# Re-ordering the batch pipeline on the tensor, scalar and vector queues, with the shared-expert `up` split into pieces and `e_y` re-based to zero

A Trainium2 kernel in raw Bass, reviewed for correctness before it was run.

## The reference

~~~python
import numpy as np
import jax
import jax.numpy as jnp
def _softmax(x, axis=-1):
    return jax.nn.softmax(x, axis=axis)
def _gelu(x):
    return jax.nn.gelu(x, approximate=True)
def _silu(x):
    return jax.nn.silu(x)
def _sigmoid(x):
    return jax.nn.sigmoid(x)
def _layernorm(x, axis=-1, eps=1e-05):
    m = jnp.mean(x, axis=axis, keepdims=True)
    v = jnp.var(x, axis=axis, keepdims=True)
    return (x - m) / jnp.sqrt(v + eps)
def _scatter_add(tgt, idx, src, axis=0):
    return tgt.at[idx].add(src)
def _segment_sum(src, seg, n):
    return jax.ops.segment_sum(src, seg, n)
kernel_name = 'mk_flamingo_gated_d1_seqx_r4_1da69b'
def setup_inputs(seed: int=0):
    np.random.seed(seed)
    _w = jnp.asarray
    def _rec_inputs():
        import jax
        import jax.numpy as jnp
        _rk = jax.random.key(seed)
        x = -7.109e-05 + 0.9999 * jax.random.normal(jax.random.fold_in(_rk, 1), (4, 512, 512), jnp.float32)
        _lenS = 512 - jax.random.randint(jax.random.fold_in(_rk, 7), (4,), 0, max(1, 512 // 4) + 1, jnp.int32)
        _lenS2 = 512 - jax.random.randint(jax.random.fold_in(_rk, 8), (4,), 0, max(1, 512 // 4) + 1, jnp.int32)
        _ctx_512P = jax.random.normal(jax.random.fold_in(_rk, 11), (4, 16, 128), jnp.float32)
        _ctx_512c = jax.random.dirichlet(jax.random.fold_in(_rk, 511), 0.3 * jnp.ones((16,), jnp.float32), (4, 512))
        _ctx_512t = jnp.einsum('bsk,bkd->bsd', _ctx_512c, _ctx_512P)
        _ctx_512t = _ctx_512t * jax.lax.rsqrt(jnp.mean(jnp.square(_ctx_512t)) + 1e-12) * 0.953939
        ctx_512 = 2.81802e-05 + 1.00001 * (_ctx_512t + 0.3 * jax.random.normal(jax.random.fold_in(_rk, 611), (4, 512, 128), jnp.float32))
        _g = jax.random.normal(jax.random.fold_in(_rk, 9001), (2, 1), jnp.float32)
        _g = jnp.sign(_g) * jnp.maximum(jnp.abs(_g), 1.0) + (_g == 0) * 1.0
        g_xattn = _g[0]
        g_ffn = _g[1]
        return (x, ctx_512, g_xattn, g_ffn)
    x, ctx_512, g_xattn, g_ffn = _rec_inputs()
    def _L0_xattn_setup():
        import jax, jax.numpy as jnp
        import numpy as np
        EPS = 1e-06
        IMAGE_DIMS = 512
        key = jax.random.key(seed)
        k1, k2, k3 = jax.random.split(key, 3)
        B, I, J, D = (16, 512, 512, 128)
        p = jax.random.normal(k1, (B, I, J), dtype=jnp.float32)
        k_v = jax.random.normal(k2, (B, J, D), dtype=jnp.float32)
        W_k = jax.random.normal(k3, (D, D), dtype=jnp.float32) * (1.0 / np.sqrt(D))
        b_k = jnp.zeros((D,), dtype=jnp.float32)
        ln_gamma = jnp.ones((J,), dtype=jnp.float32)
        ln_beta = jnp.zeros((J,), dtype=jnp.float32)
        return {'p': p, 'k_v': k_v, 'W_k': W_k, 'b_k': b_k, 'ln_gamma': ln_gamma, 'ln_beta': ln_beta}
    _L0_xattn_all = _L0_xattn_setup()
    _L0_xattn_in = {k: v for k, v in _L0_xattn_all.items() if k in ('W_k', 'b_k', 'ln_gamma', 'ln_beta')}
    del _L0_xattn_all
    def _L0_ffn_setup():
        import jax, jax.numpy as jnp
        import numpy as np
        TOP_K = 2
        CAPACITY_FACTOR = 1.0
        def _ffn(x, w1, w2):
            h = x @ w1
            x1, x2 = jnp.split(h, 2, axis=-1)
            return x1 * jax.nn.silu(x2) @ w2
        key = jax.random.key(seed)
        ks = jax.random.split(key, 6)
        B, S, D, F, E_r, E_s = (4, 512, 512, 256, 7, 1)
        sc_in = 1.0 / np.sqrt(D)
        sc_mid = 1.0 / np.sqrt(F)
        return {'x': jax.random.normal(ks[0], (B, S, D), dtype=jnp.float32), 'gate_w': jax.random.normal(ks[1], (D, E_r), dtype=jnp.float32) * sc_in, 'expert_bias': jnp.zeros((E_r,), dtype=jnp.float32), 'shared_w1': jax.random.normal(ks[2], (E_s, D, 2 * F), dtype=jnp.float32) * sc_in, 'shared_w2': jax.random.normal(ks[3], (E_s, F, D), dtype=jnp.float32) * sc_mid, 'routed_w1': jax.random.normal(ks[4], (E_r, D, 2 * F), dtype=jnp.float32) * sc_in, 'routed_w2': jax.random.normal(ks[5], (E_r, F, D), dtype=jnp.float32) * sc_mid}
    _L0_ffn_all = _L0_ffn_setup()
    _L0_ffn_in = {k: v for k, v in _L0_ffn_all.items() if k in ('gate_w', 'expert_bias', 'shared_w1', 'shared_w2', 'routed_w1', 'routed_w2')}
    del _L0_ffn_all
    return {'x': x, 'ctx_512': ctx_512, 'g_xattn': g_xattn, 'g_ffn': g_ffn, 'L0_xattn_W_k': _L0_xattn_in['W_k'], 'L0_xattn_b_k': _L0_xattn_in['b_k'], 'L0_xattn_ln_gamma': _L0_xattn_in['ln_gamma'], 'L0_xattn_ln_beta': _L0_xattn_in['ln_beta'], 'L0_ffn_gate_w': _L0_ffn_in['gate_w'], 'L0_ffn_expert_bias': _L0_ffn_in['expert_bias'], 'L0_ffn_shared_w1': _L0_ffn_in['shared_w1'], 'L0_ffn_shared_w2': _L0_ffn_in['shared_w2'], 'L0_ffn_routed_w1': _L0_ffn_in['routed_w1'], 'L0_ffn_routed_w2': _L0_ffn_in['routed_w2']}
def reference(x, ctx_512, g_xattn, g_ffn, L0_xattn_W_k, L0_xattn_b_k, L0_xattn_ln_gamma, L0_xattn_ln_beta, L0_ffn_gate_w, L0_ffn_expert_bias, L0_ffn_shared_w1, L0_ffn_shared_w2, L0_ffn_routed_w1, L0_ffn_routed_w2):
    import jax
    import jax.numpy as jnp
    def _L0_xattn_ref(p, k_v, W_k, b_k, ln_gamma, ln_beta):
        import jax, jax.numpy as jnp
        import numpy as np
        EPS = 1e-06
        IMAGE_DIMS = 512
        kv = k_v @ W_k.T + b_k
        out = jnp.einsum('bij,bjd->bid', p, kv)
        scale = IMAGE_DIMS ** (-0.5)
        sim = jnp.einsum('bid,bjd->bij', out, kv) * scale
        mu = jnp.mean(sim, axis=-1, keepdims=True)
        var = jnp.var(sim, axis=-1, keepdims=True)
        sim = (sim - mu) * jax.lax.rsqrt(var + EPS) * ln_gamma + ln_beta
        attn = jax.nn.softmax(sim, axis=-1)
        return attn
    def _L0_ffn_ref(x, gate_w, expert_bias, shared_w1, shared_w2, routed_w1, routed_w2):
        import jax, jax.numpy as jnp
        import numpy as np
        TOP_K = 2
        CAPACITY_FACTOR = 1.0
        def _ffn(x, w1, w2):
            h = x @ w1
            x1, x2 = jnp.split(h, 2, axis=-1)
            return x1 * jax.nn.silu(x2) @ w2
        B, S, D = x.shape
        E_r = gate_w.shape[1]
        T = B * S
        capacity = max(1, int(CAPACITY_FACTOR * T / E_r))
        flat_x = x.reshape(T, D)
        shared_sum = jax.vmap(_ffn, in_axes=(None, 0, 0))(flat_x, shared_w1, shared_w2).sum(0)
        gate_logits = flat_x @ gate_w + expert_bias
        aff = jax.nn.sigmoid(gate_logits)
        _, topk_idx = jax.lax.top_k(aff, TOP_K)
        mask = (topk_idx[:, :, None] == jnp.arange(E_r)[None, None, :]).any(axis=1)
        score = jnp.where(mask, aff, -1.0).T
        _, sel_idx = jax.lax.top_k(score, capacity)
        kept = jnp.take_along_axis(mask.T, sel_idx, axis=1)
        w = jnp.where(kept, jnp.take_along_axis(aff.T, sel_idx, axis=1), 0.0)
        inp = flat_x[sel_idx]
        out = jax.vmap(_ffn)(inp, routed_w1, routed_w2)
        routed_sum = jnp.zeros_like(flat_x).at[sel_idx].add(out * w[:, :, None])
        return (shared_sum + routed_sum).reshape(B, S, D)
    x = x + jnp.tanh(g_xattn[0]) * _L0_xattn_ref(_layernorm(x, axis=-1), ctx_512, L0_xattn_W_k, L0_xattn_b_k, L0_xattn_ln_gamma, L0_xattn_ln_beta)
    x = x + jnp.tanh(g_ffn[0]) * _L0_ffn_ref(_layernorm(x, axis=-1), L0_ffn_gate_w, L0_ffn_expert_bias, L0_ffn_shared_w1, L0_ffn_shared_w2, L0_ffn_routed_w1, L0_ffn_routed_w2)
    return x
_drawn_inputs = setup_inputs
def setup_inputs(seed=0):
    import zlib
    import numpy as np
    out = dict(_drawn_inputs(seed))
    spreads = {'L0_xattn_b_k': (0.0, 2.0),
     'L0_xattn_ln_gamma': (1.0, 0.6),
     'L0_xattn_ln_beta': (0.0, 2.0),
     'L0_ffn_expert_bias': (0.0, 0.1)}
    factors = {'L0_xattn_W_k': 4.323}
    for name, (base, spread) in spreads.items():
        noise = np.random.default_rng([zlib.crc32(name.encode()), seed]).standard_normal(out[name].shape)
        drawn = base * np.exp(spread * noise) if base else spread * noise
        out[name] = jnp.asarray(drawn.astype(out[name].dtype))
    for name, factor in factors.items():
        out[name] = (out[name] * factor).astype(out[name].dtype)
    return out
~~~

## The kernel before

This version passed the check below.

Parts that the change does not touch are left out, as marked.

~~~python
from contextlib import ExitStack
import numpy as np
import concourse.bass as bass
from concourse import mybir
F32 = mybir.dt.float32
F32R = mybir.dt.float32r
BF16 = mybir.dt.bfloat16
I32 = mybir.dt.int32
U32 = mybir.dt.uint32
U8 = mybir.dt.uint8
ALU = mybir.AluOpType
ACT = mybir.ActivationFunctionType
AX = mybir.AxisListType
P = 128
NB = 4
S = 512
D = 512
C = 128
T = NB * S
TT = S // P
NT = T // P
KD = D // P
F = 256
E = 7
CAP = T // E
GE = -(-CAP // P)
GSZ = [min(P, CAP - g * P) for g in range(GE)]
SIM_SCALE2 = 512.0
EPS_SIM = 1e-6
EPS_LN = 1e-5
LEVELS = 4
NIBBLE = 16
CAND = NIBBLE - 1
ROUNDS = 2 * LEVELS
W1N, W2N = KD, 2
NV = 5
def build(nc, x, ctx_in, g_x, g_f, W_k, b_k, gamma, beta, gate_w, ebias, sw1, sw2, rw1, rw2, out):
    with ExitStack() as stack:
        def alloc(where, name, shape, dt=F32):
            return where.enter_context(nc.sbuf_tensor(name, shape, dt))
        def sb(name, shape, dt=F32):
            return alloc(stack, name, shape, dt)
        def pair(where, name, shape):
            return [alloc(where, f"{name}_{part}", shape, F32R) for part in ("hi", "lo")]
        def sem(name):
            return stack.enter_context(nc.semaphore(name))
        bank = [stack.enter_context(nc.psum_tensor(f"bank{i}", [P, 512], F32)) for i in range(8)]
        h_dram = nc.dram_tensor("h_rows", [T, D], F32, kind="Internal").ap()
        ident = sb("ident", [P, P])
        later = sb("later", [P, P], BF16)
        ones = sb("ones", [P, P], BF16)
        minus = sb("minus", [P, P], BF16)
# ... lines 53 to 58 left out
        w2_raw = sb("w2_raw", [P, 2, D])
        w1s = pair(stack, "w1s", [P, KD, 2 * F])
        w2s = pair(stack, "w2s", [P, 2, D])
        w1r = [pair(stack, "w1r0", [P, KD, 2 * F])]
        w2r = [pair(stack, "w2r0", [P, 2, D])]
        xs = sb("xs", [P, NT, D])
        hT = pair(stack, "hT", [P, KD, S])
        th = sb("th", [P, 2, S])
        gf = sb("gf", [P, 2, S])
# ... lines 68 to 130 left out
        with ExitStack() as early:
# ... lines 132 to 144 left out
            gw_raw = alloc(early, "gw_raw", [P, KD, P])
            gw = pair(early, "gw", [P, KD, P])
            zT = alloc(early, "zT", [P, S])
        with ExitStack() as late:
# ... lines 149 to 172 left out
        e_ssq, e_vs, e_rs, e_scaled, e_logit, e_exp, e_vh, e_rh, e_h = (sem(n) for n in
            ("e_ssq", "e_vs", "e_rs", "e_scaled", "e_logit", "e_exp", "e_vh", "e_rh", "e_h"))
        p_hT, p_zT, p_z, p_x2, p_x1, p_y = (sem(n) for n in ("p_hT", "p_zT", "p_z", "p_x2", "p_x1", "p_y"))
        e_hi, e_hT, e_zT, e_z, e_th, e_u, e_g, e_ghi, e_glo, e_y = (sem(n) for n in
            ("e_hi", "e_hT", "e_zT", "e_z", "e_th", "e_u", "e_g", "e_ghi", "e_glo", "e_y"))
        r_sig, r_one, r_told, r_hit, r_cnt, r_flags, r_flagsP, r_hot, r_slot, r_idx = (sem(n) for n in
            ("r_sig", "r_one", "r_told", "r_hit", "r_cnt", "r_flags", "r_flagsP", "r_hot", "r_slot", "r_idx"))
# ... lines 180 to 189 left out
        HT_BANK = (4, 6, 5, 4)
        X2_BANK, X1_BANK = (5, 6), (4, 5)
        Y_BANK = (6, 4, 5, 6)
        @block.sync
        def _(sp):
# ... lines 195 to 208 left out
            sp.dma_start(w1_raw[:, :, :], sw1[0].rearrange("(k p) f -> p k f", p=P)).then_inc(ld_w1, 16)
            sp.dma_start(w2_raw[:, :, :], sw2[0].rearrange("(k p) d -> p k d", p=P)).then_inc(ld_w2, 16)
            for b in range(1, NB):
                sp.dma_start(xs[:, b * TT:(b + 1) * TT, :], x[b].rearrange("(t p) d -> p t d", p=P)).then_inc(ld_x[b], 16)
            h_rows = h_dram.rearrange("(b t p) d -> b p t d", p=P, t=TT)
            out_rows = out.rearrange("b (t p) d -> b p t d", p=P)
            ctx_rows = ctx_in.rearrange("b (t p) c -> b p t c", p=P)
            x_rows = x.rearrange("b (t p) d -> b p t d", p=P)
            with sp.Fori(0, NB - 1) as b:
                sp.wait_ge(p_ctxT, b + 1)
                sp.dma_start(ctxb[:, :, :], ctx_rows[bass.ds(b + 1, 1), :, :, :].rearrange("o p t c -> (o p) t c")).then_inc(ld_ctx, 16)
                sp.wait_ge(p_xT, TT * b + TT)
                sp.dma_start(xb[:, :, :], x_rows[bass.ds(b + 1, 1), :, :, :].rearrange("o p t d -> (o p) t d")).then_inc(ld_xb, 16)
                sp.wait_ge(e_h, b + 1)
                sp.dma_start(h_rows[bass.ds(b, 1), :, :, :].rearrange("o p t d -> (o p) t d"), h[:, :, :]).then_inc(st_h, 16)
            sp.wait_ge(w1_lo, W1N)
            sp.wait_ge(w2_lo, W2N)
            sp.dma_start(w1_raw[:, :, :], rw1[0].rearrange("(k p) f -> p k f", p=P)).then_inc(ld_w1, 16)
            sp.dma_start(w2_raw[:, :, :], rw2[0].rearrange("(k p) d -> p k d", p=P)).then_inc(ld_w2, 16)
            sp.wait_ge(e_h, NB)
            sp.dma_start(h_rows[NB - 1], h[:, :, :]).then_inc(st_h, 16)
            with sp.Fori(0, NB) as b:
                sp.wait_ge(e_y, TT * b + 2 * TT)
                sp.dma_start(out_rows[bass.ds(b, 1), :, :, :].rearrange("o p t d -> (o p) t d"),
                             xs[:, bass.ds(b * TT, TT), :]).then_inc(st_out, 16)
            w1_rows = rw1.rearrange("e (k p) f -> e p k f", p=P)
            w2_rows = rw2.rearrange("e (k p) d -> e p k d", p=P)
            with sp.Fori(1, E) as e:
                sp.wait_ge(w1_lo, W1N * e + W1N)
                sp.dma_start(w1_raw[:, :, :], w1_rows[bass.ds(e, 1), :, :, :].rearrange("o p k f -> (o p) k f")).then_inc(ld_w1, 16)
                sp.wait_ge(w2_lo, W2N * e + W2N)
                sp.dma_start(w2_raw[:, :, :], w2_rows[bass.ds(e, 1), :, :, :].rearrange("o p k d -> (o p) k d")).then_inc(ld_w2, 16)
        @block.tensor
        def _(pe):
            def transpose(out_ap, in_ap, n=P):
                return nc.tensor.transpose(out_ap, in_ap, ident[0:n, 0:n])
            def product(out_ap, pieces):
                todo = [(w[i], m[j]) for w, m in pieces for i, j in ((0, 0), (0, 1), (1, 0))]
                for n, (w, m) in enumerate(todo):
                    last = nc.tensor.matmul(out_ap, w, m, start=n == 0, stop=n == len(todo) - 1)
                return last
            def both(p, *at):
                return p[0][at], p[1][at]
            A = slice(None)
            def context(b):
                pe.wait_ge(ld_ctx, 16 * b + 16)
                if not isinstance(b, int) or b > 0:
                    pe.wait_ge(e_scaled, TT * b - 3)
                for t in range(TT):
                    last = transpose(bank[0][:, t * P:(t + 1) * P], ctxb[:, t, :])
                last.then_inc(p_ctxT, 1)
            def x_cols(b, j, bk):
                for t in range(TT):
                    last = transpose(bank[bk][:, t * P:(t + 1) * P], xb[:, t, j * P:(j + 1) * P])
                last.then_inc(p_xT, 1)
            def keys(b):
                later = not isinstance(b, int) or b > 0
                pe.wait_ge(ld_xb, 16 * b + 16)
                if later:
                    pe.wait_ge(e_scaled, TT * b - 2)
                x_cols(b, 0, 1)
                pe.wait_ge(e_ctxT, b + 1)
                if later:
                    pe.wait_ge(e_scaled, TT * b - 1)
                nc.tensor.matmul(bank[2][:, :], WkT[:, :], ctxT[:, :], start=True, stop=True).then_inc(p_kvT, 1)
            def more_x(b):
                if not isinstance(b, int) or b > 0:
# ... lines 276 to 279 left out
                pe.wait_ge(e_kvcT, b + 1)
                pe.wait_ge(e_xT, TT * b + 1)
                for t in range(TT):
                    last = transpose(bank[1][:, t * C:(t + 1) * C], kvcT[:, t * P:(t + 1) * P])
                last.then_inc(p_kvc, 1)
                x_cols(b, 3, 2)
            def attend(b):
                pe.wait_ge(e_kvc, b + 1)
                for j in range(TT):
                    if j != 1:
                        pe.wait_ge(e_xT, TT * b + max(j, 1) + 1)
                    last = nc.tensor.matmul(bank[3][:, :], kvc[:, j, :], xT[:, j, :], start=j == 0, stop=j == TT - 1)
                last.then_inc(p_outT, 1)
            def scores(b):
                pe.wait_ge(e_outT, b + 1)
                for t in range(TT):
                    nc.tensor.matmul(bank[t][:, :], outT[:, t * P:(t + 1) * P], kvcT[:, :], start=True, stop=True).then_inc(p_S, 1)
            def rows_back(f):
                later = not isinstance(f, int) or f > 0
                pe.wait_ge(e_h, f + 1)
                for k in range(KD):
                    if later and k == 0:
                        pe.wait_ge(e_g, 2 * f - 1)
                    if later and k == 1:
                        pe.wait_ge(e_u, 2 * f)
                    if later and k == 2:
                        pe.wait_ge(e_g, 2 * f)
                    if k == 3:
                        pe.wait_ge(e_hT, KD * f + 1)
                    for t in range(TT):
                        last = transpose(bank[HT_BANK[k]][:, t * P:(t + 1) * P], h[:, t, k * P:(k + 1) * P])
                    last.then_inc(p_hT, 1)
                pe.wait_ge(e_hT, KD * f + KD)
                pe.wait_ge(e_z, f + 1)
                product(bank[7][:, :], [(both(gw, A, k, A), both(hT, A, k, A)) for k in range(KD)]).then_inc(p_zT, 1)
            def logits(f):
                pe.wait_ge(e_zT, f + 1)
                for t in range(TT):
                    last = transpose(zps[:, t, :], zT[:, t * P:(t + 1) * P])
                last.then_inc(p_z, 1)
            def up(f):
                for half in range(2):
                    pe.wait_ge(e_y, TT * f + 3 + half)
                    for w_col, bk, done in ((F, X2_BANK[half], p_x2), (0, X1_BANK[half], p_x1)):
                        if half == 1 and done is p_x1:
                            pe.wait_ge(e_u, 2 * f + 1)
                        col = slice(w_col + half * P, w_col + half * P + P)
                        product(bank[bk][:, :], [(both(w1s, A, k, col), both(hT, A, k, A)) for k in range(KD)]).then_inc(done, 1)
            def down(f, t):
                pe.wait_ge(e_glo, 2 * f + 2)
                if t == 3:
                    pe.wait_ge(e_y, TT * f + TT + 1)
                col = slice(t * P, (t + 1) * P)
                product(bank[Y_BANK[t]][:, :], [(both(gT, A, k, col), both(w2s, A, k, A)) for k in range(2)]).then_inc(p_y, 1)
            pe.wait_ge(c_pool, 4)
            pe.wait_ge(ld_wk, 32)
            transpose(bank[7][:, 0:C], Wk_rows[:, :]).then_inc(c_wk, 1)
            context(0)
            pe.wait_ge(c_wkT, 1)
            for b in range(2):
                if b == 1:
                    context(1)
                keys(b)
                more_x(b)
                keys_back(b)
                attend(b)
                if b == 0:
                    scores(0)
            pe.wait_ge(c_gw, 3)
            pe.wait_ge(w1_lo, W1N)
            pe.wait_ge(w2_lo, W2N)
            scores(1)
            rows_back(0)
            logits(0)
            with pe.Fori(2, NB) as b:
                up(b - 2)
                rows_back(b - 1)
                context(b)
                keys(b)
                down(b - 2, 0)
                logits(b - 1)
                more_x(b)
                down(b - 2, 1)
                keys_back(b)
                down(b - 2, 2)
                attend(b)
                down(b - 2, 3)
                scores(b)
            up(NB - 2)
            rows_back(NB - 1)
            down(NB - 2, 0)
            logits(NB - 1)
            for t in range(1, TT):
                down(NB - 2, t)
            up(NB - 1)
            def count(r):
                for half in range(2):
                    pe.wait_ge(r_hit, 2 * r + half + 1)
                    for t in range(half * NT // 2, (half + 1) * NT // 2):
                        last = nc.tensor.matmul(counts, ones[:, :], hit[:, :, :, t], start=t == 0, stop=t == NT - 1)
                last.then_inc(r_cnt, 1)
            for r in range(ROUNDS):
                count(r)
                if r < TT:
                    down(NB - 1, r)
            pe.wait_ge(r_flags, 1)
            both_flags = flags[:, :, :, :].rearrange("p a e t -> p (a e t)")
            nc.tensor.matmul(total_ps, ones[:, :], both_flags, start=True, stop=True)
            nc.tensor.matmul(prefix_ps, later[:, :], both_flags, start=True, stop=True).then_inc(r_flagsP, 1)
            for c in range(2):
                pe.wait_ge(r_hot, c + 1)
                for t in range(NT):
                    last = nc.tensor.matmul(slots_ps, hot[:, c, :, t],
                                            place[:, c * NV:(c + 1) * NV, :, :].rearrange("p n g (e t) -> p (n g e) t", t=NT)[:, :, t],
                                            start=c == 0 and t == 0, stop=c == 1 and t == NT - 1)
            last.then_inc(r_slot, 1)
            def gathered(e, par):
                pe.wait_ge(gath[par], (e - par) * (8 * GE) + 16 * GE)
                for k in range(KD):
                    if not isinstance(e, int) or e > 0:
                        pe.wait_ge(f_hgT, KD * e - KD + k + 1)
                    for g in range(GE):
                        last = transpose(bank[k][:, g * P:g * P + GSZ[g]], xg[par][0:GSZ[g], g, k * P:(k + 1) * P], GSZ[g])
                    last.then_inc(q_hgT, 1)
            def routed_up(e, par):
                pe.wait_ge(f_hgT, KD * e + KD)
                pe.wait_ge(w1_lo, W1N * e + 2 * W1N)
                for half in range(2):
                    for part, (w_col, done) in enumerate(((F, q_x2), (0, q_x1))):
                        bk = 2 * half + part
                        if not isinstance(e, int) or e > 0:
                            pe.wait_ge(f_y, GE * e - GE + bk + 1) if bk < GE else pe.wait_ge(f_g, 2 * e)
                        col = slice(w_col + half * P, w_col + half * P + P)
                        product(bank[4 + bk][:, 0:CAP], [(both(w1r[par], A, k, col), both(hgT, A, k, A)) for k in range(KD)]).then_inc(done, 1)
            def routed_down(e, par):
                pe.wait_ge(f_glo, 2 * e + 2)
                pe.wait_ge(w2_lo, W2N * e + 2 * W2N)
                for g in range(GE):
                    col = slice(g * P, g * P + GSZ[g])
                    product(bank[4 + g][0:GSZ[g], :], [(both(gT, A, k, col), both(w2r[par], A, k, A)) for k in range(2)]).then_inc(q_y, 1)
            pe.wait_ge(e_y, TT * NB + TT)
            gathered(0, 0)
            routed_up(0, 0)
            with pe.Fori(1, E, 2) as e:
                gathered(e, 1)
                routed_down(e - 1, 0)
                routed_up(e, 1)
                gathered(e + 1, 0)
                routed_down(e, 1)
                routed_up(e + 1, 0)
            routed_down(E - 1, 0)
        @block.scalar
        def _(act):
            def copy(dst, src):
                return nc.scalar.activation(dst, src, ACT.Copy)
            def upper_w1(n, w1, k):
                if k == 0:
                    act.wait_ge(ld_w1, 16 * n + 16)
                copy(w1[0][:, k, :], w1_raw[:, k, :]).then_inc(w1_hi, 1)
            def upper_w2(n, w2, k):
                if k == 0:
                    act.wait_ge(ld_w2, 16 * n + 16)
                copy(w2[0][:, k, :], w2_raw[:, k, :]).then_inc(w2_hi, 1)
            def upper_weights(n, w1, w2):
                for k in range(W1N):
                    upper_w1(n, w1, k)
                for k in range(W2N):
                    upper_w2(n, w2, k)
            def x_copy(b, j, bk):
                act.wait_ge(p_xT, TT * b + j + 1)
                copy(xT[:, j, :], bank[bk][:, :]).then_inc(e_xT, 1)
            def front(b):
                act.wait_ge(p_ctxT, b + 1)
                copy(ctxT[:, :], bank[0][:, :]).then_inc(e_ctxT, 1)
                x_copy(b, 0, 1)
                act.wait_ge(p_kvT, b + 1)
                nc.scalar.activation(kvT[:, :], bank[2][:, :], ACT.Identity, bias=bk_col[:, 0:1],
                                     accum_out=kvsum[:, :]).then_inc(e_kvT, 1)
                x_copy(b, 1, 3)
                x_copy(b, 2, 0)
                act.wait_ge(p_kvc, b + 1)
                copy(kvc[:, :, :].rearrange("p t c -> p (t c)"), bank[1][:, :]).then_inc(e_kvc, 1)
                x_copy(b, 3, 2)
                act.wait_ge(p_outT, b + 1)
                copy(outT[:, :], bank[3][:, :]).then_inc(e_outT, 1)
            def squares(b):
                if not isinstance(b, int) or b > 0:
                    act.wait_ge(e_h, b)
                for t in range(TT):
                    act.wait_ge(p_S, TT * b + t + 1)
                    nc.scalar.activation(prob[:, t, :], bank[t][:, :], ACT.Square, accum_out=ssq[:, t:t + 1]).then_inc(e_ssq, 1)
            def exps(b):
                for t in range(TT):
                    act.wait_ge(e_logit, TT * b + t + 1)
                    nc.scalar.activation(prob[:, t, :], prob[:, t, :], ACT.Exp, bias=nmax[:, t:t + 1], scale=-1.0,
                                         accum_out=esum[:, t:t + 1]).then_inc(e_exp, 1)
            def rows_upper(f):
                for k in range(KD):
                    act.wait_ge(p_hT, KD * f + k + 1)
                    copy(hT[0][:, k, :], bank[HT_BANK[k]][:, :]).then_inc(e_hi, 1)
                act.wait_ge(p_zT, f + 1)
                copy(zT[:, :], bank[7][:, :]).then_inc(e_zT, 1)
            def gate_tanh(f, half):
                act.wait_ge(p_x2, 2 * f + half + 1)
                nc.scalar.activation(th[:, half, :], bank[X2_BANK[half]][:, :], ACT.Tanh, scale=0.5).then_inc(e_th, 1)
            def gate_upper(f, half):
                act.wait_ge(e_g, 2 * f + half + 1)
                copy(gT[0][:, half, :], gf[:, half, :]).then_inc(e_ghi, 1)
            act.wait_ge(c_wk, 1)
            copy(WkT[:, :], bank[7][:, 0:C]).then_inc(c_wkT, 1)
            front(0)
            act.wait_ge(ld_rows, 16 * 6)
            nc.scalar.activation(gt[:, :], gates[:, :], ACT.Tanh).then_inc(c_tanh, 1)
            squares(0)
            copy(gw[0][:, :, :], gw_raw[:, :, :]).then_inc(c_gw, 1)
            upper_weights(0, w1s, w2s)
            exps(0)
            front(1)
            squares(1)
            rows_upper(0)
            with act.Fori(2, NB) as b:
                gate_tanh(b - 2, 0)
                exps(b - 1)
                gate_upper(b - 2, 0)
                gate_tanh(b - 2, 1)
                gate_upper(b - 2, 1)
                rows_upper(b - 1)
                front(b)
                squares(b)
            gate_tanh(NB - 2, 0)
            exps(NB - 1)
            gate_upper(NB - 2, 0)
            gate_tanh(NB - 2, 1)
            gate_upper(NB - 2, 1)
            rows_upper(NB - 1)
            gate_tanh(NB - 1, 0)
            act.wait_ge(e_z, NB + 1)
            nc.scalar.activation(wt[:, :, :].rearrange("p e t -> p (e t)"), z[:, :, :].rearrange("p e t -> p (e t)"),
                                 ACT.Tanh, scale=0.5).then_inc(r_sig, 1)
            gate_upper(NB - 1, 0)
            gate_tanh(NB - 1, 1)
            gate_upper(NB - 1, 1)
            upper_weights(1, w1r[0], w2r[0])
            def gathered_upper(e):
                for k in range(KD):
                    act.wait_ge(q_hgT, KD * e + k + 1)
                    copy(hgT[0][:, k, :], bank[k][:, 0:CAP]).then_inc(f_hi, 1)
            def routed_tanh(e, half):
                act.wait_ge(q_x2, 2 * e + half + 1)
                nc.scalar.activation(th[:, half, 0:CAP], bank[4 + 2 * half][:, 0:CAP], ACT.Tanh, scale=0.5).then_inc(f_th, 1)
            def routed_gate_upper(e, half):
                act.wait_ge(f_g, 2 * e + half + 1)
                copy(gT[0][:, half, 0:CAP], gf[:, half, 0:CAP]).then_inc(f_ghi, 1)
            def scaled(e, par, g):
                if g == 0:
                    act.wait_ge(y_landed, e + 1)
                act.wait_ge(q_y, GE * e + g + 1)
                w = wslot[0:GSZ[g], g * E + e:g * E + e + 1] if isinstance(e, int) else wslot[0:GSZ[g], bass.ds(e + g * E, 1)]
                nc.scalar.activation(yr[par][0:GSZ[g], g, :], bank[4 + g][0:GSZ[g], :], ACT.Copy, scale=w).then_inc(f_y, 1)
            def expert(e, par):
                first, last = isinstance(e, int) and e == 0, isinstance(e, int) and e == E - 1
                w1, w2 = w1r[1 - par], w2r[1 - par]
                gathered_upper(e)
                for g in range(GE):
                    if not last:
                        upper_w1(e + 2, w1, g)
                    if not first:
                        scaled(e - 1, 1 - par, g)
                routed_tanh(e, 0)
# ... lines 549 to 566 left out
        def _(pool):
# ... lines 568 to 574 left out
            g_.affine_select(out=ident[:, :], in_=ident[:, :], compare_op=ALU.not_equal, fill=1.0, base=0,
                             pattern=[[-1, P]], channel_multiplier=1).then_inc(c_pool, 1)
            g_.affine_select(out=later[:, :], in_=minus[:, :], compare_op=ALU.is_ge, fill=0.0, base=0,
                             pattern=[[-1, P]], channel_multiplier=1).then_inc(c_pool, 1)
            g_.iota(prefi[:, :, 0], [[-1, E]], base=E, channel_multiplier=0).then_inc(c_iota, 1)
            g_.iota(row_i[:, :], [[0, 1]], base=0, channel_multiplier=1).then_inc(c_iota, 1)
            g_.iota(tile_i[:, :], [[1, NT]], base=0, channel_multiplier=0).then_inc(c_iota, 1)
            for step, dst in ((NIBBLE, high), (1, low)):
                g_.iota(dst[:, :, :], [[step, CAND], [0, NT]], base=step, channel_multiplier=0,
                        allow_small_or_imprecise_dtypes=True).then_inc(c_iota, 1)
            g_.iota(group[:, :, :], [[1, GE], [0, E * NT]], base=0, channel_multiplier=0,
                    allow_small_or_imprecise_dtypes=True).then_inc(c_iota, 1)
            g_.iota(iota_s[:, :, :], [[1, P], [0, NT]], base=1, channel_multiplier=0,
                    allow_small_or_imprecise_dtypes=True).then_inc(c_iota, 1)
            def inverse_root_scores(b):
                pool.wait_ge(e_vs, b + 1)
# ... lines 591 to 594 left out
            def lower_weights(n, w1, w2):
                for w, raw, pieces, hi, lo in ((w1, w1_raw, W1N, w1_hi, w1_lo), (w2, w2_raw, W2N, w2_hi, w2_lo)):
                    for k in range(pieces):
                        pool.wait_ge(hi, pieces * n + k + 1)
                        g_.tensor_tensor(w[1][:, k, :], raw[:, k, :], w[0][:, k, :].bitcast(F32), ALU.subtract).then_inc(lo, 1)
            inverse_root_scores(0)
            lower_weights(0, w1s, w2s)
            inverse_root_rows(0)
            with pool.Fori(1, NB) as b:
# ... lines 604 to 632 left out
            rows = out.rearrange("b s d -> (b s) d")
            g_.sem_inc(y_landed, 2)
            gather(0)
            gather(1)
            pool.wait_ge(st_out, 16 * NB)
            for e in range(E):
                if e + 2 < E:
                    pool.wait_ge(q_hgT, KD * e + KD)
                    gather(e + 2)
                if e >= 1:
                    pool.wait_ge(scat[(e - 1) % 2], 16 * GE * ((e - 1) // 2 + 1))
                    g_.sem_inc(y_landed, 1)
                pool.wait_ge(f_y, GE * (e + 1))
                for g in range(GE):
                    g_.indirect_dma_start(rows, index(e, g), yr[e % 2][0:GSZ[g], g, :], None, bounds_check=T - 1,
                                          compute_op=ALU.add).then_inc(scat[e % 2], 16)
            for i in range(2):
                pool.wait_ge(scat[i], 16 * GE * len(range(i, E, 2)))
        @block.vector
        def _(dve):
            v = nc.vector
            def settle():
                return v.drain()
            v.sem_inc(e_y, TT)
            v.sem_inc(e_z, 1)
            def tile_of(t):
                return xs[:, t, :] if isinstance(t, int) else xs[:, bass.ds(t, 1), :].rearrange("p o d -> p (o d)")
            def x_stats(b):
                for t in range(TT):
                    v.bn_stats(bnx[:, t, :], tile_of(b * TT + t))
                settle()
                for t in range(TT):
                    v.bn_aggr(mvx[:, t, :], bnx[:, t, :])
                settle()
                v.tensor_scalar(vq[:, :], mvx[:, :, 1], EPS_LN, EPS_SIM * SIM_SCALE2, ALU.add, ALU.mult)
            def centre_keys(b):
                dve.wait_ge(e_kvT, b + 1)
                v.tensor_scalar(kvsum[:, :], kvsum[:, :], 1.0 / S, None, ALU.mult)
                settle()
                v.tensor_scalar(kvcT[:, :], kvT[:, :], kvsum[:, 0:1], None, ALU.subtract).then_inc(e_kvcT, 1)
            def score_variance(b):
                dve.wait_ge(e_ssq, TT * b + TT)
                v.scalar_tensor_tensor(vs[:, :], ssq[:, :], 1.0 / S, vq[:, :], ALU.mult, ALU.add).then_inc(e_vs, 1)
            def softmax_inputs(b):
                dve.wait_ge(e_rs, b + 1)
                for t in range(TT):
# ... lines 679 to 712 left out
            def rows_lower(f):
                for k in range(KD):
                    dve.wait_ge(e_hi, KD * f + k + 1)
                    v.tensor_tensor(hT[1][:, k, :], bank[HT_BANK[k]][:, :], hT[0][:, k, :].bitcast(F32), ALU.subtract).then_inc(e_hT, 1)
            def take_logits(f):
                dve.wait_ge(p_z, f + 1)
                zt = z[:, :, f * TT:(f + 1) * TT] if isinstance(f, int) else z[:, :, bass.ds(f * TT, TT)]
                v.tensor_tensor(zt.rearrange("p e t -> p t e"), zps[:, :, 0:E], bc(eb[:, :].unsqueeze(1), [P, TT, E]), ALU.add).then_inc(e_z, 1)
            def gate(f, half):
                dve.wait_ge(e_th, 2 * f + half + 1)
                v.scalar_tensor_tensor(th[:, half, :], th[:, half, :], 1.0, bank[X2_BANK[half]][:, :], ALU.add, ALU.mult).then_inc(e_u, 1)
                settle()
                dve.wait_ge(p_x1, 2 * f + half + 1)
                v.scalar_tensor_tensor(gf[:, half, :], th[:, half, :], 0.5, bank[X1_BANK[half]][:, :], ALU.mult, ALU.mult).then_inc(e_g, 1)
            def gate_lower(f, half):
                dve.wait_ge(e_ghi, 2 * f + half + 1)
                v.tensor_tensor(gT[1][:, half, :], gf[:, half, :], gT[0][:, half, :].bitcast(F32), ALU.subtract).then_inc(e_glo, 1)
            def add_shared(f, t):
                dve.wait_ge(p_y, TT * f + t + 1)
                v.scalar_tensor_tensor(tile_of(f * TT + t), bank[Y_BANK[t]][:, :], gt[:, 1:2], tile_of(f * TT + t),
                                       ALU.mult, ALU.add).then_inc(e_y, 1)
            dve.wait_ge(ld_x[0], 16)
            x_stats(0)
            centre_keys(0)
            dve.wait_ge(c_iota, 7)
            v.tensor_copy(pref[:, :, :], prefi[:, :, :])
            v.tensor_copy(row_f[:, :], row_i[:, :])
            v.tensor_copy(tile_f[:, :], tile_i[:, :])
            v.memset(nofirst[:, :, :, :], 1.0)
            settle()
            v.memset(nofirst[:, :, :, 0:1], 0.0)
            dve.wait_ge(ld_rows, 16 * 6)
            dve.wait_ge(c_tanh, 1)
            score_variance(0)
            softmax_inputs(0)
            dve.wait_ge(c_gw, 2)
            v.tensor_tensor(gw[1][:, :, :], gw_raw[:, :, :], gw[0][:, :, :].bitcast(F32), ALU.subtract).then_inc(c_gw, 1)
            add_attention(0)
            row_stats(0)
            centre_keys(1)
            for b in range(1, NB):
                dve.wait_ge(ld_x[b], 16)
            x_stats(1)
            normalise(0)
            score_variance(1)
            rows_lower(0)
            take_logits(0)
            with dve.Fori(2, NB) as b:
                softmax_inputs(b - 1)
                gate(b - 2, 0)
                add_attention(b - 1)
                row_stats(b - 1)
                gate_lower(b - 2, 0)
                gate(b - 2, 1)
                normalise(b - 1)
                gate_lower(b - 2, 1)
                x_stats(b)
                rows_lower(b - 1)
                add_shared(b - 2, 0)
                centre_keys(b)
                take_logits(b - 1)
                add_shared(b - 2, 1)
                add_shared(b - 2, 2)
                add_shared(b - 2, 3)
                score_variance(b)
            softmax_inputs(NB - 1)
            gate(NB - 2, 0)
            add_attention(NB - 1)
            row_stats(NB - 1)
            gate_lower(NB - 2, 0)
            gate(NB - 2, 1)
            normalise(NB - 1)
            gate_lower(NB - 2, 1)
            rows_lower(NB - 1)
            add_shared(NB - 2, 0)
            take_logits(NB - 1)
            for t in range(1, TT):
                add_shared(NB - 2, t)
            settle()
            v.tensor_scalar(signs[:, :, :], z[:, :, :].bitcast(I32), 31, -2 ** 31, ALU.arith_shift_right, ALU.bitwise_or)
            settle()
            v.tensor_tensor(ordered[:, :, :], z[:, :, :].bitcast(I32), signs[:, :, :], ALU.bitwise_xor)
            def per_token(ap):
                return bc(ap.unsqueeze(1), [P, E, NT])
            def choose(src, dst):
                v.tensor_reduce(m1[:, :], src[:, :, :].rearrange("p e t -> p t e"), AX.X, ALU.max)
                settle()
                v.tensor_tensor(eq[:, :, :], src[:, :, :], per_token(m1[:, :]), ALU.is_equal)
                settle()
                v.tensor_tensor(key[:, :, :], eq[:, :, :], bc(pref[:, :, :], [P, E, NT]), ALU.mult)
                settle()
                v.tensor_reduce(m1[:, :], key[:, :, :].rearrange("p e t -> p t e"), AX.X, ALU.max)
                settle()
                v.tensor_tensor(dst, key[:, :, :], per_token(m1[:, :]), ALU.is_equal)
                settle()
            choose(z, one[:, 0, :, :])
            v.scalar_tensor_tensor(z2[:, :, :], one[:, 0, :, :], -3.0e38, z[:, :, :], ALU.mult, ALU.add)
            settle()
            choose(z2, one[:, 1, :, :])
            v.tensor_tensor(mask[:, :, :], one[:, 0, :, :], one[:, 1, :, :], ALU.add).then_inc(r_one, 1)
# ... lines 813 to 817 left out
            for half in range(2):
                gate(NB - 1, half)
                gate_lower(NB - 1, half)
            def per_expert(ap):
                return bc(ap.unsqueeze(2), [P, E, NT])
            def find_digit(r, scores, thresholds, step):
                for half in range(2):
                    ts = slice(half * NT // 2, (half + 1) * NT // 2)
                    v.tensor_tensor(hit[:, :, :, ts], bc(scores[:, :, ts].unsqueeze(2), [P, E, CAND, NT // 2]),
                                    bc(thresholds[:, :, ts].unsqueeze(1), [P, E, CAND, NT // 2]), ALU.is_ge).then_inc(r_hit, 1)
                if 1 <= r <= TT:
                    add_shared(NB - 1, r - 1)
                dve.wait_ge(r_cnt, r + 1)
                v.tensor_scalar(reach[:, :, :].rearrange("p e c -> p (e c)"), counts, float(CAP), float(step), ALU.is_ge, ALU.mult)
# ... lines 832 to 834 left out
            for l in range(LEVELS):
                if l == 0:
                    scores = plane[:, LEVELS - 1, :, :]
                else:
                    v.scalar_tensor_tensor(rest[:, :, :], above_by[:, :, :], 512.0, plane[:, LEVELS - 1 - l, :, :], ALU.mult, ALU.add)
                    settle()
# ... lines 841 to 912 left out
            def expert(e, par):
                last = isinstance(e, int) and e == E - 1
                gathered_lower(e)
                if not last:
# ... lines 917 to 935 left out
_INS = ["x", "ctx_512", "g_xattn", "g_ffn", "L0_xattn_W_k", "L0_xattn_b_k", "L0_xattn_ln_gamma",
        "L0_xattn_ln_beta", "L0_ffn_gate_w", "L0_ffn_expert_bias", "L0_ffn_shared_w1",
        "L0_ffn_shared_w2", "L0_ffn_routed_w1", "L0_ffn_routed_w2"]
def kernel(**inputs):
# ... lines 940 to 943 left out
    for name in _INS:
        a = np.ascontiguousarray(inputs[name])
        arrays[f"in_{name}"] = a
        args.append(nc.dram_tensor(f"in_{name}", a.shape, mybir.dt.from_np(a.dtype), kind="ExternalInput").ap())
    args.append(nc.dram_tensor("out_0", (NB, S, D), F32, kind="ExternalOutput").ap())
# ... lines 949 to 952 left out
~~~

## The change

The change rearranges the steady-state loop so that the shared expert's up-projection for block b-2 fills the gaps in the attention of block b. The four `down` products and the transposes of the next block's rows then follow `scores(b)`. `up` becomes one call per half and part, `out_copy` is split from `front`, and the gate-logit product is issued per k as each slice of `hT` lands. The PSUM hand-over in `rows_back` is re-expressed in `e_y`, which now counts finished `add_shared` tiles from zero.

~~~diff
--- before.py
+++ after.py
@@ -227,9 +227,9 @@
             sp.dma_start(w2_raw[:, :, :], rw2[0].rearrange("(k p) d -> p k d", p=P)).then_inc(ld_w2, 16)
             sp.wait_ge(e_h, NB)
             sp.dma_start(h_rows[NB - 1], h[:, :, :]).then_inc(st_h, 16)
             with sp.Fori(0, NB) as b:
-                sp.wait_ge(e_y, TT * b + 2 * TT)
+                sp.wait_ge(e_y, TT * b + TT)
                 sp.dma_start(out_rows[bass.ds(b, 1), :, :, :].rearrange("o p t d -> (o p) t d"),
                              xs[:, bass.ds(b * TT, TT), :]).then_inc(st_out, 16)
             w1_rows = rw1.rearrange("e (k p) f -> e p k f", p=P)
             w2_rows = rw2.rearrange("e (k p) d -> e p k d", p=P)
@@ -241,12 +241,12 @@
         @block.tensor
         def _(pe):
             def transpose(out_ap, in_ap, n=P):
                 return nc.tensor.transpose(out_ap, in_ap, ident[0:n, 0:n])
-            def product(out_ap, pieces):
+            def product(out_ap, pieces, first=True, final=True):
                 todo = [(w[i], m[j]) for w, m in pieces for i, j in ((0, 0), (0, 1), (1, 0))]
                 for n, (w, m) in enumerate(todo):
-                    last = nc.tensor.matmul(out_ap, w, m, start=n == 0, stop=n == len(todo) - 1)
+                    last = nc.tensor.matmul(out_ap, w, m, start=first and n == 0, stop=final and n == len(todo) - 1)
                 return last
             def both(p, *at):
                 return p[0][at], p[1][at]
             A = slice(None)
@@ -298,38 +298,36 @@
                 later = not isinstance(f, int) or f > 0
                 pe.wait_ge(e_h, f + 1)
                 for k in range(KD):
                     if later and k == 0:
-                        pe.wait_ge(e_g, 2 * f - 1)
+                        pe.wait_ge(e_y, TT * f - 2)
                     if later and k == 1:
-                        pe.wait_ge(e_u, 2 * f)
-                    if later and k == 2:
-                        pe.wait_ge(e_g, 2 * f)
+                        pe.wait_ge(e_y, TT * f)
                     if k == 3:
                         pe.wait_ge(e_hT, KD * f + 1)
                     for t in range(TT):
                         last = transpose(bank[HT_BANK[k]][:, t * P:(t + 1) * P], h[:, t, k * P:(k + 1) * P])
                     last.then_inc(p_hT, 1)
-                pe.wait_ge(e_hT, KD * f + KD)
                 pe.wait_ge(e_z, f + 1)
-                product(bank[7][:, :], [(both(gw, A, k, A), both(hT, A, k, A)) for k in range(KD)]).then_inc(p_zT, 1)
+                for k in range(KD):
+                    pe.wait_ge(e_hT, KD * f + k + 1)
+                    done = product(bank[7][:, :], [(both(gw, A, k, A), both(hT, A, k, A))], k == 0, k == KD - 1)
+                done.then_inc(p_zT, 1)
             def logits(f):
                 pe.wait_ge(e_zT, f + 1)
                 for t in range(TT):
                     last = transpose(zps[:, t, :], zT[:, t * P:(t + 1) * P])
                 last.then_inc(p_z, 1)
-            def up(f):
-                for half in range(2):
-                    pe.wait_ge(e_y, TT * f + 3 + half)
-                    for w_col, bk, done in ((F, X2_BANK[half], p_x2), (0, X1_BANK[half], p_x1)):
-                        if half == 1 and done is p_x1:
-                            pe.wait_ge(e_u, 2 * f + 1)
-                        col = slice(w_col + half * P, w_col + half * P + P)
-                        product(bank[bk][:, :], [(both(w1s, A, k, col), both(hT, A, k, A)) for k in range(KD)]).then_inc(done, 1)
+            def up(f, half, part):
+                if half == 1 and part == 1:
+                    pe.wait_ge(e_u, 2 * f + 1)
+                bk, done = (X2_BANK[half], p_x2) if part == 0 else (X1_BANK[half], p_x1)
+                col = slice((1 - part) * F + half * P, (1 - part) * F + half * P + P)
+                product(bank[bk][:, :], [(both(w1s, A, k, col), both(hT, A, k, A)) for k in range(KD)]).then_inc(done, 1)
             def down(f, t):
                 pe.wait_ge(e_glo, 2 * f + 2)
                 if t == 3:
-                    pe.wait_ge(e_y, TT * f + TT + 1)
+                    pe.wait_ge(e_y, TT * f + 1)
                 col = slice(t * P, (t + 1) * P)
                 product(bank[Y_BANK[t]][:, :], [(both(gT, A, k, col), both(w2s, A, k, A)) for k in range(2)]).then_inc(p_y, 1)
             pe.wait_ge(c_pool, 4)
             pe.wait_ge(ld_wk, 32)
@@ -349,30 +347,36 @@
             pe.wait_ge(w1_lo, W1N)
             pe.wait_ge(w2_lo, W2N)
             scores(1)
             rows_back(0)
-            logits(0)
             with pe.Fori(2, NB) as b:
-                up(b - 2)
-                rows_back(b - 1)
+                up(b - 2, 0, 0)
+                up(b - 2, 0, 1)
+                logits(b - 2)
+                up(b - 2, 1, 0)
                 context(b)
                 keys(b)
-                down(b - 2, 0)
-                logits(b - 1)
+                up(b - 2, 1, 1)
                 more_x(b)
-                down(b - 2, 1)
                 keys_back(b)
-                down(b - 2, 2)
                 attend(b)
-                down(b - 2, 3)
                 scores(b)
-            up(NB - 2)
+                for t in range(TT):
+                    down(b - 2, t)
+                rows_back(b - 1)
+            up(NB - 2, 0, 0)
+            up(NB - 2, 0, 1)
+            logits(NB - 2)
+            up(NB - 2, 1, 0)
+            up(NB - 2, 1, 1)
+            for t in range(TT):
+                down(NB - 2, t)
             rows_back(NB - 1)
-            down(NB - 2, 0)
+            up(NB - 1, 0, 0)
             logits(NB - 1)
-            for t in range(1, TT):
-                down(NB - 2, t)
-            up(NB - 1)
+            up(NB - 1, 0, 1)
+            up(NB - 1, 1, 0)
+            up(NB - 1, 1, 1)
             def count(r):
                 for half in range(2):
                     pe.wait_ge(r_hit, 2 * r + half + 1)
                     for t in range(half * NT // 2, (half + 1) * NT // 2):
@@ -416,9 +420,9 @@
                 pe.wait_ge(w2_lo, W2N * e + 2 * W2N)
                 for g in range(GE):
                     col = slice(g * P, g * P + GSZ[g])
                     product(bank[4 + g][0:GSZ[g], :], [(both(gT, A, k, col), both(w2r[par], A, k, A)) for k in range(2)]).then_inc(q_y, 1)
-            pe.wait_ge(e_y, TT * NB + TT)
+            pe.wait_ge(e_y, TT * NB)
             gathered(0, 0)
             routed_up(0, 0)
             with pe.Fori(1, E, 2) as e:
                 gathered(e, 1)
@@ -459,8 +463,9 @@
                 x_copy(b, 2, 0)
                 act.wait_ge(p_kvc, b + 1)
                 copy(kvc[:, :, :].rearrange("p t c -> p (t c)"), bank[1][:, :]).then_inc(e_kvc, 1)
                 x_copy(b, 3, 2)
+            def out_copy(b):
                 act.wait_ge(p_outT, b + 1)
                 copy(outT[:, :], bank[3][:, :]).then_inc(e_outT, 1)
             def squares(b):
                 if not isinstance(b, int) or b > 0:
@@ -487,30 +492,33 @@
                 copy(gT[0][:, half, :], gf[:, half, :]).then_inc(e_ghi, 1)
             act.wait_ge(c_wk, 1)
             copy(WkT[:, :], bank[7][:, 0:C]).then_inc(c_wkT, 1)
             front(0)
+            out_copy(0)
             act.wait_ge(ld_rows, 16 * 6)
             nc.scalar.activation(gt[:, :], gates[:, :], ACT.Tanh).then_inc(c_tanh, 1)
             squares(0)
             copy(gw[0][:, :, :], gw_raw[:, :, :]).then_inc(c_gw, 1)
             upper_weights(0, w1s, w2s)
             exps(0)
             front(1)
+            out_copy(1)
             squares(1)
             rows_upper(0)
             with act.Fori(2, NB) as b:
                 gate_tanh(b - 2, 0)
                 exps(b - 1)
+                gate_tanh(b - 2, 1)
                 gate_upper(b - 2, 0)
-                gate_tanh(b - 2, 1)
+                front(b)
                 gate_upper(b - 2, 1)
+                out_copy(b)
+                squares(b)
                 rows_upper(b - 1)
-                front(b)
-                squares(b)
             gate_tanh(NB - 2, 0)
             exps(NB - 1)
+            gate_tanh(NB - 2, 1)
             gate_upper(NB - 2, 0)
-            gate_tanh(NB - 2, 1)
             gate_upper(NB - 2, 1)
             rows_upper(NB - 1)
             gate_tanh(NB - 1, 0)
             act.wait_ge(e_z, NB + 1)
@@ -652,9 +660,8 @@
         def _(dve):
             v = nc.vector
             def settle():
                 return v.drain()
-            v.sem_inc(e_y, TT)
             v.sem_inc(e_z, 1)
             def tile_of(t):
                 return xs[:, t, :] if isinstance(t, int) else xs[:, bass.ds(t, 1), :].rearrange("p o d -> p (o d)")
             def x_stats(b):
@@ -755,40 +762,38 @@
             x_stats(1)
             normalise(0)
             score_variance(1)
             rows_lower(0)
-            take_logits(0)
             with dve.Fori(2, NB) as b:
                 softmax_inputs(b - 1)
                 gate(b - 2, 0)
+                take_logits(b - 2)
                 add_attention(b - 1)
+                centre_keys(b)
+                gate_lower(b - 2, 0)
                 row_stats(b - 1)
-                gate_lower(b - 2, 0)
                 gate(b - 2, 1)
                 normalise(b - 1)
                 gate_lower(b - 2, 1)
                 x_stats(b)
+                score_variance(b)
+                for t in range(TT):
+                    add_shared(b - 2, t)
                 rows_lower(b - 1)
-                add_shared(b - 2, 0)
-                centre_keys(b)
-                take_logits(b - 1)
-                add_shared(b - 2, 1)
-                add_shared(b - 2, 2)
-                add_shared(b - 2, 3)
-                score_variance(b)
             softmax_inputs(NB - 1)
             gate(NB - 2, 0)
+            take_logits(NB - 2)
             add_attention(NB - 1)
+            gate_lower(NB - 2, 0)
             row_stats(NB - 1)
-            gate_lower(NB - 2, 0)
             gate(NB - 2, 1)
+            gate_lower(NB - 2, 1)
             normalise(NB - 1)
-            gate_lower(NB - 2, 1)
+            for t in range(TT):
+                add_shared(NB - 2, t)
             rows_lower(NB - 1)
-            add_shared(NB - 2, 0)
             take_logits(NB - 1)
-            for t in range(1, TT):
-                add_shared(NB - 2, t)
+            settle()
             settle()
             v.tensor_scalar(signs[:, :, :], z[:, :, :].bitcast(I32), 31, -2 ** 31, ALU.arith_shift_right, ALU.bitwise_or)
             settle()
             v.tensor_tensor(ordered[:, :, :], z[:, :, :].bitcast(I32), signs[:, :, :], ALU.bitwise_xor)
~~~

## The check

The check is the build for the chip, then a run in the instruction-level simulator with its race detector on. The run must end, and the outputs must be finite and agree with the reference within bounds. The ways it can end:

A. it passes
B. a data race: two accesses to the same memory (SBUF, PSUM or DRAM) that nothing orders, a PSUM bank conflict among them
C. a semaphore race: a wait that different increments can meet, or an increment or clear that is not ordered with a wait and can change what the wait sees
D. deadlock or hang: instructions wait on each other for ever, whether the build finds the cycle, the simulator stops, or the run times out
E. NaN or inf turns up in an output or on the way
F. wrong values: finite, but they differ from the reference by more than the check allows
G. a read of memory that was never written or still holds another tile's data, or an access out of bounds
H. the build refuses the kernel: no space, an operand or instruction that the hardware rules do not allow, or a check of the builder such as low-precision accumulation
I. the chip stops the program with an error

## The review, before the run

**PSUM banks 4 to 6.**
- `rows_back(f)` writes banks 4, 6, 5, 4 after the `down` products (banks 6, 4, 5, 6).
- `e_y >= TT*f - 2` means `add_shared(f-1, 1)` has read bank 4. `e_y >= TT*f` covers banks 5 and 6. The second use of bank 4 waits for `e_hT >= KD*f + 1`.
- `up(f,0,0)`, `up(f,0,1)` and `up(f,1,0)` need no wait, because the logit product has already waited for `e_hT` up to `KD*f + KD`.
- `up(f,1,1)` re-uses bank 5 behind `e_u >= 2*f + 1`.
- `down` waits for `e_glo >= 2*f + 2`, and `down(f,3)` re-uses bank 6 behind `e_y >= TT*f + 1`. All safe.

**Bank 7.** The logit product waits for `e_z >= f + 1`, that is `take_logits(f-1)`. `logits` waits for `e_zT`. Splitting the product by k keeps one start and one stop. Safe.

**`e_y` counts.** The initial increment is gone. Every visible wait kept from the old version dropped by TT: the output store (`TT*b + TT`), `down` (`TT*f + 1`) and the routed phase (`TT*NB`). 16 increments meet a final wait of 16.

**SBUF re-use.**
- `hT` is rewritten only after `p_hT` of `rows_back(b-1)`, which follows every `up(b-2)` on the tensor queue.
- `gT`, `gf` and `th` of block f are written only after products that follow `down(f-1)`.
- `zT` is rewritten after `p_zT`, issued after `logits(b-2)`.
- `kvcT` is rewritten by the earlier `centre_keys(b)` after `e_kvT`, hence after `keys(b)` and `scores(b-1)`.

**Deadlock, trip b=2.**
- `softmax_inputs(1)` frees `context(2)`. `gate(0,0)` gives `e_u` 1 for `up(0,1,1)`.
- `front(2)` gives `e_kvT` 3, `centre_keys(2)` gives `e_kvcT` 3, and then `keys_back`, `attend`, `out_copy` and `scores` follow.
- `squares(2)` needs `e_h` 2, which `normalise(1)` gives without needing `scores(2)`.
- `down(0,*)`, `add_shared(0,*)` and `rows_back(1)` then complete.
- The tail also closes: `take_logits(3)` needs only `logits(3)`, issued right after `up(3,0,0)`. No cycle found.

**Same-engine ordering on the vector queue (least trusted).** `x_stats(b)` ends with

`v.tensor_scalar(vq[:, :], mvx[:, :, 1], EPS_LN, ...)`

This instruction carries no increment and no `settle()` follows it. The new loop calls `score_variance(b)` directly afterwards, and its only instruction reads `vq[:, :]`.

Between the two stands only `dve.wait_ge(e_ssq, TT * b + TT)`. That increment comes from the scalar engine's `squares(b)`. The only vector progress that `squares(b)` waits for directly is `e_h >= b`, from `normalise(b-1)`, which precedes `x_stats(b)`. The scores it reads pass through `centre_keys(b)`, also earlier than `x_stats(b)`. No chain leads from completion of the `vq` write to its read.

The old loop placed `centre_keys(b)` between them, and its `settle()` drained the `vq` write. Moving `centre_keys` up removed that drain. The other two calls remain covered. `x_stats(0)` is followed by `centre_keys(0)`. `x_stats(1)` is followed by `normalise(0)`, whose `e_h` gates `squares(1)`.

The kernel drains every other dependent vector pair: inside `x_stats`, in `gate`, in `choose`, and even between the two `nofirst` memsets. The Trainium skill's page "VectorE: DVE Perf Modes" says that queue order alone does not make a same-engine read-after-write safe. A semaphore wait on another engine's work does not prove this write has landed. The exposure occurs on trips b=2 and b=3. Values would probably still be right, since `squares(b)` takes far longer than the write, but a race detector judges ordering.

**Other same-engine pairs.** `gate_lower` waits on `e_ghi`, which follows `e_g`. `gate(b-2,1)` drains before `normalise(b-1)`. The doubled `settle()` before `signs` is harmless.

**Numerics, shapes, build.** The accumulation order of each product is unchanged, and no new operand form appears.

Chances: A 12%, B 75%, C 2%, D 5%, E 1%, F 2%, G 1%, H 1%, I 1%.

Forecast: B

## The result

The version failed with a data race.

~~~text
RaceCondition: Single-core race (core 0)
READ(vq) without proper synchronization with prior op WRITE(vq) which is DVE instruction #114, but this READ is only synchronized with DVE instructions through #113.
Prior Instruction I-2190 : DVE TensorScalarPtr out=[dt.float32@vq_set:[[4, 128], [1, 4]]] in=[dt.float32@mvx_set+1:[[8, 128], [2, 4]], 0.00001, 0.000512] op0=AluOpType.add reverse0=False op1=AluOpType.mult reverse1=False apply_transpose=False is_tensor_scalar_addr=False is_scalar_tensor_tensor=False is_tensor_tensor_scan=False negate_second_output=False 
Current Instruction I-2194 : DVE TensorScalarPtr wait:S[e_ssq]>=R[DVE_tmp_2191] out=[dt.float32@vs_set:[[4, 128], [1, 4]]] in=[dt.float32@ssq_set:[[4, 128], [1, 4]], 0.001953125, dt.float32@vq_set:[[4, 128], [1, 4]]] op0=AluOpType.mult reverse0=False op1=AluOpType.add reverse1=False apply_transpose=False is_tensor_scalar_addr=False is_scalar_tensor_tensor=True is_tensor_tensor_scan=False negate_second_output=False  update:S[e_vs]++1
~~~

## The repair

A later version passed the same check. Against the failing version:

~~~diff
--- before.py
+++ after.py
@@ -666,18 +666,19 @@
                 return xs[:, t, :] if isinstance(t, int) else xs[:, bass.ds(t, 1), :].rearrange("p o d -> p (o d)")
             def x_stats(b):
                 for t in range(TT):
                     v.bn_stats(bnx[:, t, :], tile_of(b * TT + t))
                 settle()
                 for t in range(TT):
                     v.bn_aggr(mvx[:, t, :], bnx[:, t, :])
                 settle()
                 v.tensor_scalar(vq[:, :], mvx[:, :, 1], EPS_LN, EPS_SIM * SIM_SCALE2, ALU.add, ALU.mult)
+                settle()
             def centre_keys(b):
                 dve.wait_ge(e_kvT, b + 1)
                 v.tensor_scalar(kvsum[:, :], kvsum[:, :], 1.0 / S, None, ALU.mult)
                 settle()
                 v.tensor_scalar(kvcT[:, :], kvT[:, :], kvsum[:, 0:1], None, ALU.subtract).then_inc(e_kvcT, 1)
             def score_variance(b):
                 dve.wait_ge(e_ssq, TT * b + TT)
                 v.scalar_tensor_tensor(vs[:, :], ssq[:, :], 1.0 / S, vq[:, :], ALU.mult, ALU.add).then_inc(e_vs, 1)
             def softmax_inputs(b):
~~~

## Why

**The fault.** `x_stats(b)` ends with `v.tensor_scalar(vq[:, :], mvx[:, :, 1], EPS_LN, EPS_SIM * SIM_SCALE2, ALU.add, ALU.mult)`. This write of `vq` has no `then_inc`, and no `settle()` follows it. The rewritten vector loop then runs

`x_stats(b)`
`score_variance(b)`

and `score_variance(b)` reads `vq[:, :]` as the second tensor of its `scalar_tensor_tensor`. Only `dve.wait_ge(e_ssq, TT * b + TT)` stands between the two.

**Why the wait does not order them.** `e_ssq` is raised by `squares(b)` on the scalar engine. It could carry the write's completion only if something upstream of it waited on a vector instruction at or after the write.
- `squares(b)` waits for `e_h`, which `normalise(b - 1)` supplies before `x_stats(b)`.
- The scores it squares come from `scores(b)`, which depends on `e_kvcT` from `centre_keys(b)`. In the new order that call also comes before `x_stats(b)`.
- `add_shared` and `rows_lower(b - 1)`, which raise `e_y` and `e_hT`, now come after `score_variance(b)`.

**How the message fits.** The write is vector instruction #114 and the read is synchronised through #113. The second `settle()` of `x_stats` stands directly before the `vq` write, so the reader's knowledge of its own queue ends just short of that write. The current instruction waits on `S[e_ssq]>=R[DVE_tmp_2191]`, a register value. Only the `score_variance(b)` inside `dve.Fori(2, NB)` has a loop-variable threshold; the calls with 0 and 1 have constants. So the fault is in the loop, not the prologue.

**Why the earlier version passed.** There `rows_lower(b - 1)`, `add_shared(b - 2, 0)` and `centre_keys(b)` stood between `x_stats(b)` and `score_variance(b)`. `centre_keys` contains a `settle()` after the `vq` write. Its `e_kvcT` increment also came after that write and led through `keys_back` and `scores` to `e_ssq`. Moving the call up took both away. The old order had two more routes from behind the write to `e_ssq`: `e_hT` of `rows_lower(b - 1)` through `rows_back(b - 1)`, and `e_y` of `add_shared(b - 2, 0)` through `down(b - 2, 3)`, both waited for on the tensor queue before `scores(b)`. Those calls now follow the read. Any of these could have satisfied the detector; the runs do not show which one it used.

**The repair.** One line is added: `settle()` after the `vq` write in `x_stats`. A drain waits until the engine is idle, so the write has landed before `score_variance(b)` starts. This is a real cure. It does not depend on the duration of other engines' work, and it stays with the writer, so moving `x_stats` again does not lose this drain.

The drain is also run in `x_stats(0)`, which the following `centre_keys(0)` already covered, and in `x_stats(1)`, whose order passed before the change. A single `settle()` between the two calls in the loop should be enough; not run.

**What has nothing to do with it.** The re-based `e_y`, the split `up`, the logit product issued per k, the moved `out_copy` and the doubled `settle()` before `signs` are unchanged in the passing version. The check therefore accepts them.

**What is not settled.** The message does not name the trip; by the code both trips of the loop lack the order. Whether any value was stale in the failing run is not shown.

## On a chip

It could do harm on a chip: the Trainium skill's page "VectorE: DVE Perf Modes" reports stale reads measured between consecutive vector instructions with no semaphore between them, and the wait on `e_ssq`, which the message shows as part of the reading instruction, is not an intervening vector instruction. If `squares(b)` had already finished when the vector queue reached the wait, `score_variance(b)` could take the previous block's `vq` and give a finite but wrong `vs`. Since `vq` carries the factor 0.000512, it is not shown that the output would move by more than the check allows. How often this timing would occur is not shown, and this kernel was not run on a chip.

## The review in hindsight

The review was right in both letter and place. The deciding step was to ask what `e_ssq` proves about the vector queue: "The only vector progress that `squares(b)` waits for directly is `e_h >= b`, from `normalise(b-1)`, which precedes `x_stats(b)`." It followed that wait back through the scalar and tensor queues and found no increment after the `vq` write.

Three statements are weaker than they look. "Values would probably still be right, since `squares(b)` takes far longer than the write" compares durations, but `squares(b)` does not wait for `x_stats(b)`. It may be finished before the write starts, and then the wait passes at once.

"Moving `centre_keys` up removed that drain" is true but incomplete. The move also took away the `e_kvcT` route through `scores(b)` to `e_ssq`, and the moves of `add_shared` and `rows_lower` put their increments behind the read.

"The kernel drains every other dependent vector pair" claims more than could be checked with parts of the vector code left out. `gate_lower` relies on a semaphore chain through the scalar engine instead.

## What to carry to other kernels

When calls on one engine's queue are re-ordered, list for each write its next reader on the same engine, and check that a drain, or a wait that depends on that write's completion, still stands between them. A helper may have been safe only because the call after it contained a drain or raised a semaphore. A wait on another engine orders such a pair only if that engine's work waited, through some chain, for a compute instruction of the writing engine at or after the write in question. A drain placed directly after the write inside the helper moves with the helper; readers on other engines, and earlier readers of the buffer being overwritten, still need their own check.
